# Graph attention, then top-2 mixture-of-experts feed-forward, each with layernorm and residual

A Trainium2 kernel in raw Bass, and a series of changes to it. Each change is traced through the code, then its result is given.

The kernel walks 16 blocks of 512 tokens, and each block has 44 numbered preparation steps (attention, second layernorm, router) and 22 chunks of 128 hidden units computed for all experts and weighted by gates. `over_blocks` gives every compute engine the same interleaving: chunk c of block b, step 22 + c of block b + 1, step c of block b + 2, after a lead-in that runs block 0's preparation and steps 0 to 21 of block 1's. PE fills eight PSUM banks, ScalarE does most copies, Silu and exponentials, DVE the reductions, gating and most low halves, Pool the hidden products, the masking and `w2_lo`, and SP the DMAs. Matrix operands of the router and experts are split into a coarse and a fine fp32r half, and `split_product` sums three of the four products. Counting semaphores order every handover between engines, with thresholds computed from the block and chunk number.

## The reference

~~~python
import numpy as np
import jax
import jax.numpy as jnp
def _softmax(x, axis=-1):
    return jax.nn.softmax(x, axis=axis)
def _gelu(x):
    return jax.nn.gelu(x, approximate=True)
def _silu(x):
    return jax.nn.silu(x)
def _sigmoid(x):
    return jax.nn.sigmoid(x)
def _layernorm(x, axis=-1, eps=1e-05):
    m = jnp.mean(x, axis=axis, keepdims=True)
    v = jnp.var(x, axis=axis, keepdims=True)
    return (x - m) / jnp.sqrt(v + eps)
def _scatter_add(tgt, idx, src, axis=0):
    return tgt.at[idx].add(src)
def _segment_sum(src, seg, n):
    return jax.ops.segment_sum(src, seg, n)
kernel_name = 'mk_adj_ffn_d1_adj_r2_36823b'
def setup_inputs(seed: int=0):
    np.random.seed(seed)
    _w = jnp.asarray
    def _rec_inputs():
        import jax
        import jax.numpy as jnp
        _gk = jax.random.key(seed)
        x = -0.0002928 + 1 * jax.random.normal(jax.random.fold_in(_gk, 1), (128, 64, 128), jnp.float32)
        _a = jax.random.bernoulli(jax.random.fold_in(_gk, 2), 0.125, (64, 64))
        _a = jnp.logical_or(_a, jnp.swapaxes(_a, -1, -2))
        _a = jnp.logical_or(_a, jnp.eye(64, dtype=bool))
        adj = _a.astype(jnp.int32)
        return (x, adj)
    x, adj = _rec_inputs()
    def _L0_gnn_setup():
        import jax, jax.numpy as jnp
        import numpy as np
        ALPHA = 0.2
        NEG_INF = -1000000000000.0
        key = jax.random.key(seed)
        k1, k2, k3, k4, k5 = jax.random.split(key, 5)
        B, N, C_in, C_out = (8, 1024, 128, 128)
        inp = jax.random.normal(k1, (B, N, C_in), dtype=jnp.float32)
        adj = jax.random.randint(k2, (N, N), 0, 2, dtype=jnp.int32)
        limit = 1.414 * np.sqrt(6.0 / (C_in + C_out))
        W1 = jax.random.uniform(k3, (C_in, C_out), jnp.float32, -limit, limit)
        W2 = jax.random.uniform(k4, (C_in, C_out), jnp.float32, -limit, limit)
        W3 = jax.random.uniform(k5, (C_in, C_out), jnp.float32, -limit, limit)
        return {'inp': inp, 'adj': adj, 'W1': W1, 'W2': W2, 'W3': W3}
    _L0_gnn_all = _L0_gnn_setup()
    _L0_gnn_in = {k: v for k, v in _L0_gnn_all.items() if k in ('W1', 'W2', 'W3')}
    del _L0_gnn_all
    def _L0_ffn_setup():
        import jax, jax.numpy as jnp
        import numpy as np
        N_EXPERTS = 8
        TOP_K = 2
        key = jax.random.key(seed)
        ks = jax.random.split(key, 5)
        B, T, C, E, H = (8, 1024, 128, 8, 341)
        scale = 1.0 / np.sqrt(C)
        return {'x': jax.random.normal(ks[0], (B, T, C), dtype=jnp.float32), 'router_w': jax.random.normal(ks[1], (E, C), dtype=jnp.float32) * scale, 'w1': jax.random.normal(ks[2], (E, H, C), dtype=jnp.float32) * scale, 'w2': jax.random.normal(ks[3], (E, C, H), dtype=jnp.float32) * (1.0 / np.sqrt(H)), 'w3': jax.random.normal(ks[4], (E, H, C), dtype=jnp.float32) * scale}
    _L0_ffn_all = _L0_ffn_setup()
    _L0_ffn_in = {k: v for k, v in _L0_ffn_all.items() if k in ('router_w', 'w1', 'w2', 'w3')}
    del _L0_ffn_all
    return {'x': x, 'adj': adj, 'L0_gnn_W1': _L0_gnn_in['W1'], 'L0_gnn_W2': _L0_gnn_in['W2'], 'L0_gnn_W3': _L0_gnn_in['W3'], 'L0_ffn_router_w': _L0_ffn_in['router_w'], 'L0_ffn_w1': _L0_ffn_in['w1'], 'L0_ffn_w2': _L0_ffn_in['w2'], 'L0_ffn_w3': _L0_ffn_in['w3']}
def reference(x, adj, L0_gnn_W1, L0_gnn_W2, L0_gnn_W3, L0_ffn_router_w, L0_ffn_w1, L0_ffn_w2, L0_ffn_w3):
    import jax
    import jax.numpy as jnp
    def _L0_gnn_ref(inp, adj, W1, W2, W3):
        import jax, jax.numpy as jnp
        import numpy as np
        ALPHA = 0.2
        NEG_INF = -1000000000000.0
        h1 = jnp.einsum('bnc,cd->bnd', inp, W1)
        h2 = jnp.einsum('bnc,cd->bnd', inp, W2)
        h3 = jnp.einsum('bnc,cd->bnd', inp, W3)
        e = jnp.einsum('bnd,bmd->bnm', h1, h2)
        e = jax.nn.leaky_relu(e, ALPHA)
        e = jnp.where(adj[None, :, :] > 0, e, NEG_INF)
        attention = jax.nn.softmax(e, axis=-1)
        h_prime = jnp.einsum('bnm,bmd->bnd', attention, h3)
        return jax.nn.relu(h_prime)
    def _L0_ffn_ref(x, router_w, w1, w2, w3):
        import jax, jax.numpy as jnp
        import numpy as np
        N_EXPERTS = 8
        TOP_K = 2
        B, T, C = x.shape
        flat = x.reshape(-1, C)
        logits = flat @ router_w.T
        probs = jax.nn.softmax(logits, axis=-1)
        topk_probs, topk_idx = jax.lax.top_k(probs, TOP_K)
        topk_probs = topk_probs / (jnp.sum(topk_probs, axis=-1, keepdims=True) + 1e-09)
        onehot = jax.nn.one_hot(topk_idx, N_EXPERTS, dtype=flat.dtype)
        gates = jnp.einsum('nk,nke->ne', topk_probs, onehot)
        h1 = jnp.einsum('nc,ehc->neh', flat, w1)
        h3 = jnp.einsum('nc,ehc->neh', flat, w3)
        h = jax.nn.silu(h1) * h3
        y = jnp.einsum('neh,ech->nec', h, w2)
        out = jnp.einsum('ne,nec->nc', gates, y)
        return out.reshape(B, T, C)
    x = x + _L0_gnn_ref(_layernorm(x, axis=-1), adj, L0_gnn_W1, L0_gnn_W2, L0_gnn_W3)
    x = x + _L0_ffn_ref(_layernorm(x, axis=-1), L0_ffn_router_w, L0_ffn_w1, L0_ffn_w2, L0_ffn_w3)
    return x
_drawn_inputs = setup_inputs
def setup_inputs(seed=0):
    import zlib
    import numpy as np
    out = dict(_drawn_inputs(seed))
    spreads = {}
    factors = {}
    for name, (base, spread) in spreads.items():
        noise = np.random.default_rng([zlib.crc32(name.encode()), seed]).standard_normal(out[name].shape)
        drawn = base * np.exp(spread * noise) if base else spread * noise
        out[name] = jnp.asarray(drawn.astype(out[name].dtype))
    for name, factor in factors.items():
        out[name] = (out[name] * factor).astype(out[name].dtype)
    return out
~~~

## The kernel

This version passes the check below.

~~~python
from contextlib import ExitStack
import concourse.bass as bass
from concourse import mybir
BATCH, N, C = 128, 64, 128
E, H = 8, 341
P = 128
T = BATCH * N
BT = 512
NB = T // BT
TI = BT // P
FULL = H // P
REST = H - FULL * P
PURE = E * FULL
MIXED = -(-E * REST // P)
CH = PURE + MIXED
LAG = 4
ALPHA, NEG, EPS, TOP_EPS = 0.2, 1e12, 1e-5, 1e-9
TINY = 2.0 ** -126
SEGMENTS = []
for _k in range(MIXED):
    _p = 0
    while _p < P:
        _e = min((_k * P + _p) // REST, E - 1)
        _end = P if _e == E - 1 else min(P, (_e + 1) * REST - _k * P)
        SEGMENTS.append((_k, _p, _end, _e))
        _p = _end
SOON = 2
LATE_DMAS = 1 + len(SEGMENTS)
IDLE = range(29, 34)
HEAD = 18
def kernel_body(nc, x, adj, gnn_w1T, gnn_w2T, gnn_w3, routerT, w1T, w3T, w2, outT):
    fp32, fp32r, i32 = mybir.dt.float32, mybir.dt.float32r, mybir.dt.int32
    ALU, ACT, X = mybir.AluOpType, mybir.ActivationFunctionType, mybir.AxisListType.X
    PE, DVE, SCA, POOL, SP = nc.tensor, nc.vector, nc.scalar, nc.gpsimd, nc.sync
    x_blocks = x.rearrange("(b t p) c -> p b t c", t=TI, p=P)
    gate_rows = [nc.dram_tensor(f"gate_rows{i}", (E, BT), fp32).ap() for i in range(2)]
    with ExitStack() as ctx:
        def sb(name, shape, dt=fp32):
            return ctx.enter_context(nc.sbuf_tensor(name, shape, dt))
        def pair(name, shape, dt=fp32, n=2):
            return [sb(f"{name}{i}", shape, dt) for i in range(n)]
        def bank(name):
            return ctx.enter_context(nc.psum_tensor(name, [P, BT], fp32))
        def sem(name):
            return ctx.enter_context(nc.semaphore(name))
        ident = sb("ident", [P, P])
        adj_sb = sb("adj_sb", [P, N], i32)
        mask = sb("mask", [P, TI, N])
        no_edge = sb("no_edge", [P, TI, N])
        tie = sb("tie", [P, TI, E, E])
        minus_half, eps = sb("minus_half", [P, TI]), sb("eps", [P, TI])
        g1T, g2T, g3 = sb("g1T", [P, C]), sb("g2T", [P, C]), sb("g3", [P, C])
        scores_w = sb("scores_w", [P, C])
        rw = sb("rw", [P, P])
        rw_hi, rw_lo = sb("rw_hi", [P, P], fp32r), sb("rw_lo", [P, P], fp32r)
        w1_hi, w1_lo = sb("w1_hi", [P, CH, P], fp32r), sb("w1_lo", [P, CH, P], fp32r)
        w3_hi, w3_lo = sb("w3_hi", [P, CH, P], fp32r), sb("w3_lo", [P, CH, P], fp32r)
        w2_hi, w2_lo = sb("w2_hi", [P, CH, P], fp32r), sb("w2_lo", [P, CH, P], fp32r)
        gate = pair("gate", [P, E + MIXED, BT])
        w1_in = gate[1][:, 0:6, :].rearrange("p a b -> p (a b)")[:, 0:CH * P].rearrange("p (c k) -> p c k", k=P)
        w3_in = gate[1][:, 6:12, :].rearrange("p a b -> p (a b)")[:, 0:CH * P].rearrange("p (c k) -> p c k", k=P)
        w2_in = gate[0][:, E:E + 6, :].rearrange("p a b -> p (a b)")[:, 0:CH * P].rearrange("p (c k) -> p c k", k=P)
        x_in = pair("x_in", [P, TI, C])
        stats = sb("stats", [P, TI, 6])
        apart, squares = sb("apart", [P, TI]), sb("squares", [P, TI])
        mean, var_eps, rstd = sb("mean", [P, TI]), sb("var_eps", [P, TI]), sb("rstd", [P, TI])
        xn = sb("xn", [P, TI, C])
        xnT = sb("xnT", [P, BT])
        qT = sb("qT", [P, BT])
        v = sb("v", [P, TI, C])
        small_e = sb("small_e", [P, TI, N])
        scores = sb("scores", [P, TI, N])
        row_max = sb("row_max", [P, TI])
        probs = sb("probs", [P, TI, P])
        row_sum = sb("row_sum", [P, TI])
        row_scale = sb("row_scale", [P, TI])
        probsT = sb("probsT", [P, TI, P])
        att = sb("att", [P, TI, C])
        x2 = pair("x2", [P, TI, C])
        mean2, var_eps2, rstd2 = sb("mean2", [P, TI]), sb("var_eps2", [P, TI]), sb("rstd2", [P, TI])
        xn2 = sb("xn2", [P, TI, C])
        xT_hi, xT_lo = pair("xT_hi", [P, BT], fp32r), pair("xT_lo", [P, BT], fp32r)
        logitsT = sb("logitsT", [P, BT])
        logits = sb("logits", [P, TI, E])
        top = sb("top", [P, TI])
        shifted = sb("shifted", [P, TI, E])
        expo = sb("expo", [P, TI, E])
        total = sb("total", [P, TI])
        prob = sb("prob", [P, TI, E])
        above = sb("above", [P, TI, E, E])
        rank = sb("rank", [P, TI, E])
        gates = sb("gates", [P, TI, E])
        gatesT = sb("gatesT", [TI * E, P])
        act = pair("act", [P, BT])
        gated = pair("gated", [P, BT])
        hid = pair("hid", [P, BT], n=4)
        hid_hi, hid_lo = pair("hid_hi", [P, BT], fp32r, 4), pair("hid_lo", [P, BT], fp32r, 4)
        y_out = sb("y_out", [P, BT])
        h1_ps, h3_ps = [bank("h1_ps0"), bank("h1_ps1")], [bank("h3_ps0"), bank("h3_ps1")]
        y_ps = bank("y_ps")
        A, B, D = bank("att_ps0"), bank("att_ps1"), bank("router_ps")
        gnn_in, adj_in, x_arrived = sem("gnn_in"), sem("adj_in"), sem("x_arrived")
        w1_arrived, w3_arrived, w2_arrived = sem("w1_arrived"), sem("w3_arrived"), sem("w2_arrived")
        pool_step, ident_set, consts_set, masks_set = (sem(n) for n in ("pool_step", "ident_set", "consts_set", "masks_set"))
        wprod_ps, wprod_set, edges_set = sem("wprod_ps"), sem("wprod_set"), sem("edges_set")
        hi_split, lo_split_dve, lo_split_pool = sem("hi_split"), sem("lo_split_dve"), sem("lo_split_pool")
        att_step = sem("att_step")
        moments_set, rstd_set, xn_set, xT_ps, xT_set = (sem(n) for n in ("moments_set", "rstd_set", "xn_set", "xT_ps", "xT_set"))
        q_ps, q_set, v_ps, v_set, e_ps = (sem(n) for n in ("q_ps", "q_set", "v_ps", "v_set", "e_ps"))
        small_set, leaky_set, kept_set, masked_set, shifted_set = (sem(n) for n in ("small_set", "leaky_set", "kept_set", "masked_set", "shifted_set"))
        probs_set, scale_set, pT_ps, pT_set, pv_ps = (sem(n) for n in ("probs_set", "scale_set", "pT_ps", "pT_set", "pv_ps"))
        att_set, x2_set = sem("att_set"), sem("x2_set")
        router_step = sem("router_step")
        moments2_set, rstd2_set, xn2_set, x2T_ps, xhi_set = (sem(n) for n in ("moments2_set", "rstd2_set", "xn2_set", "x2T_ps", "xhi_set"))
        xlo_set, lgT_ps, lgT_set, lg_ps, lg_shifted = (sem(n) for n in ("xlo_set", "lgT_ps", "lgT_set", "lg_ps", "lg_shifted"))
        lg_exp, gates_set, gT_ps, gT_set = (sem(n) for n in ("lg_exp", "gates_set", "gT_ps", "gT_set"))
        rows_written, gate_soon, gate_late = sem("rows_written"), sem("gate_soon"), sem("gate_late")
        h1_done, h3_done, act_set, gated_set = (sem(n) for n in ("h1_done", "h3_done", "act_set", "gated_set"))
        hid_set, hhi_set, hlo_set, w2_done = (sem(n) for n in ("hid_set", "hhi_set", "hlo_set", "w2_done"))
        y_set, out_stored = sem("y_set"), sem("out_stored")
        graphs = [slice(0, N), slice(N, P)]
        def own_scores(at):
            return B[at, :].rearrange("p (t m) -> p t m", t=TI)[:, :, at]
        block = ctx.enter_context(nc.Block())
        def wait(eng, s, count):
            if not isinstance(count, int) or count > 0:
                eng.wait_ge(s, count)
        def over_blocks(eng, start, prepare, multiply, finish=None):
            def turn(b, par, chunks=True, next_block=True, block_after=True):
                for c in range(CH):
                    if chunks:
                        multiply(b, par, c)
                    if next_block:
                        prepare(b + 1, 1 - par, CH + c)
                    if block_after:
                        prepare(b + 2, par, c)
                    if chunks and finish:
                        finish(b, par, c)
            start()
            steps = [k for k in range(2 * CH) if k not in IDLE]
            for i, k in enumerate(steps):
                prepare(0, 0, k)
                if 0 <= i - HEAD < CH:
                    prepare(1, 1, i - HEAD)
            for k in range(len(steps) - HEAD, CH):
                prepare(1, 1, k)
            turn(0, 0)
            with eng.Fori(0, (NB - 4) // 2) as i:
                turn(i * 2 + 1, 1)
                turn(i * 2 + 2, 0)
            turn(NB - 3, 1)
            turn(NB - 2, 0, block_after=False)
            turn(NB - 1, 1, next_block=False, block_after=False)
        @block.sync
        def _(sp):
            def load_x(n, par):
                wait(sp, moments_set, n)
                sp.dma_start(x_in[par][:], x_blocks[:, n] if isinstance(n, int) else
                             x_blocks[:, bass.ds(n, 1)].rearrange("p b t c -> p (b t) c")).then_inc(x_arrived, 16)
            def load_gates(n, par):
                sp.wait_ge(gT_set, n + 1)
                sp.dma_start(gate_rows[par].rearrange("e (t p) -> t e p", t=TI), gatesT[:]).then_inc(rows_written, 16)
                sp.wait_ge(rows_written, n * 16 + 16)
                if isinstance(n, int) and n == 0:
                    sp.wait_ge(lo_split_dve, 3)
                    sp.wait_ge(lo_split_pool, 1)
                for e0, e1, signal in ((0, SOON, gate_soon), (SOON, E, gate_late)):
                    sp.dma_start(gate[par][:, e0:e1, :].rearrange("p e t -> p (e t)"),
                                 gate_rows[par][e0:e1].rearrange("e t -> (e t)").partition_broadcast(P)).then_inc(signal, 16)
                for k, p0, p1, e in SEGMENTS:
                    sp.dma_start(gate[par][p0:p1, E + k, :],
                                 gate_rows[par][e].partition_broadcast(p1 - p0)).then_inc(gate_late, 16)
            def store_out(n):
                sp.wait_ge(y_set, n + 1)
                sp.dma_start(outT[:, bass.ds(n * BT, BT)], y_out[:]).then_inc(out_stored, 16)
            def start():
                load_x(0, 0)
                sp.dma_start(g1T[:], gnn_w1T).then_inc(gnn_in, 16)
                sp.dma_start(g2T[:], gnn_w2T).then_inc(gnn_in, 16)
                sp.dma_start(g3[:], gnn_w3).then_inc(gnn_in, 16)
                sp.dma_start(rw[:], routerT).then_inc(gnn_in, 16)
                sp.dma_start(adj_sb[0:N, :], adj).then_inc(adj_in, 16)
                sp.dma_start(adj_sb[N:P, :], adj).then_inc(adj_in, 16)
                sp.dma_start(w1_in, w1T.rearrange("c (k h) -> c k h", h=P)).then_inc(w1_arrived, 16)
                sp.dma_start(w3_in, w3T.rearrange("c (k h) -> c k h", h=P)).then_inc(w3_arrived, 16)
                sp.dma_start(w2_in, w2.rearrange("(k h) c -> h k c", h=P)).then_inc(w2_arrived, 16)
                load_x(1, 1)
                load_x(2, 0)
                load_gates(0, 0)
            def turn(b, par, load=True, gates=True):
                if load:
                    load_x(b + 3, 1 - par)
                if not isinstance(b, int) or b > 0:
                    store_out(b - 1)
                if gates:
                    load_gates(b + 1, 1 - par)
            start()
            turn(0, 0)
            with sp.Fori(0, (NB - 4) // 2) as i:
                turn(i * 2 + 1, 1)
                turn(i * 2 + 2, 0)
            turn(NB - 3, 1, load=False)
            turn(NB - 2, 0, load=False)
            turn(NB - 1, 1, load=False, gates=False)
            store_out(NB - 1)
            sp.wait_ge(out_stored, NB * 16)
        @block.tensor
        def _(pe):
            def split_product(out, hi_w, lo_w, hi_x, lo_x, start=True, stop=True):
                PE.matmul(out, hi_w, hi_x, start=start, stop=False, skip_group_check=True)
                PE.matmul(out, hi_w, lo_x, start=False, stop=False, skip_group_check=True)
                return PE.matmul(out, lo_w, hi_x, start=False, stop=stop, skip_group_check=True)
            def prepare(n, par, k):
                if k == 5:
                    pe.wait_ge(xn_set, n + 1)
                    wait(pe, pT_set, n)
                    for t in range(TI):
                        last = PE.transpose(A[:, t * P:(t + 1) * P], xn[:, t, :], ident[:])
                    last.then_inc(xT_ps, 1)
                if k == 7:
                    pe.wait_ge(xT_set, n + 1)
                    wait(pe, att_set, n)
                    PE.matmul(B[:], scores_w[:], xnT[:], start=True, stop=True).then_inc(q_ps, 1)
                if k == 8:
                    for t in range(TI):
                        last = PE.matmul(A[:, t * P:(t + 1) * P], xnT[:, t * P:(t + 1) * P], g3[:],
                                         start=True, stop=True, skip_group_check=True)
                    last.then_inc(v_ps, 1)
                if k == 9:
                    pe.wait_ge(q_set, n + 1)
                    for t in range(TI):
                        at = slice(t * P, (t + 1) * P)
                        last = PE.matmul(B[:, at], qT[:, at], xnT[:, at], start=True, stop=True,
                                         skip_group_check=True)
                    last.then_inc(e_ps, 1)
                if k == 14:
                    pe.wait_ge(probs_set, n + 1)
                    pe.wait_ge(v_set, n + 1)
                    for t in range(TI):
                        last = PE.transpose(A[:, t * P:(t + 1) * P], probs[:, t, :], ident[:])
                    last.then_inc(pT_ps, 1)
                if k == 15:
                    pe.wait_ge(pT_set, n + 1)
                    for t in range(TI):
                        last = PE.matmul(B[:, t * P:(t + 1) * P], probsT[:, t, :], v[:, t, :],
                                         start=True, stop=True, skip_group_check=True)
                    last.then_inc(pv_ps, 1)
                if k == 23:
                    pe.wait_ge(xn2_set, n + 1)
                    wait(pe, gT_set, n)
                    for t in range(TI):
                        last = PE.transpose(D[:, t * P:(t + 1) * P], xn2[:, t, :], ident[:])
                    last.then_inc(x2T_ps, 1)
                if k == 25:
                    pe.wait_ge(xlo_set, n + 1)
                    if isinstance(n, int) and n == 0:
                        pe.wait_ge(lo_split_dve, 1)
                    split_product(D[:], rw_hi[:], rw_lo[:], xT_hi[par][:], xT_lo[par][:]).then_inc(lgT_ps, 1)
                if k == 27:
                    pe.wait_ge(lgT_set, n + 1)
                    for t in range(TI):
                        last = PE.transpose(D[:, t * P:(t + 1) * P], logitsT[:, t * P:(t + 1) * P], ident[:])
                    last.then_inc(lg_ps, 1)
                if k == 39:
                    pe.wait_ge(gates_set, n + 1)
                    PE.transpose(D[0:TI * E, 0:P], gates[:].rearrange("p t e -> p (t e)"),
                                 ident[:]).then_inc(gT_ps, 1)
            def start():
                pe.wait_ge(gnn_in, 64)
                PE.matmul(B[:, 0:C], g1T[:], g2T[:], start=True, stop=True).then_inc(wprod_ps, 1)
                pe.wait_ge(ident_set, 1)
                pe.wait_ge(wprod_set, 1)
            def multiply(b, par, c):
                g, i = b * CH + c, par * CH + c
                if c == 0:
                    pe.wait_ge(xlo_set, b + 1)
                    if isinstance(b, int) and b == 0:
                        pe.wait_ge(lo_split_dve, 3)
                wait(pe, act_set, g - 1)
                split_product(h1_ps[i % 2][:], w1_hi[:, c, :], w1_lo[:, c, :],
                              xT_hi[par][:], xT_lo[par][:]).then_inc(h1_done, 1)
                wait(pe, gated_set, g - 1)
                split_product(h3_ps[i % 2][:], w3_hi[:, c, :], w3_lo[:, c, :],
                              xT_hi[par][:], xT_lo[par][:]).then_inc(h3_done, 1)
                if c >= LAG:
                    pe.wait_ge(hlo_set, g - LAG + 1)
                    if c == LAG:
                        if isinstance(b, int) and b == 0:
                            pe.wait_ge(lo_split_pool, 1)
                        wait(pe, y_set, b)
                    split_product(y_ps[:], w2_hi[:, c - LAG, :], w2_lo[:, c - LAG, :],
                                  hid_hi[(i - LAG) % 4][:], hid_lo[(i - LAG) % 4][:],
                                  start=(c == LAG), stop=False).then_inc(w2_done, 1)
                    if c == LAG:
                        for t in range(TI):
                            PE.matmul(y_ps[:, t * P:(t + 1) * P], x2[par][:, t, :], ident[:],
                                      start=False, stop=False, skip_group_check=True)
                elif not isinstance(b, int) or b > 0:
                    tail_product(b, par, c)
            def tail_product(b, par, c):
                g, i = b * CH + c - LAG, (par * CH + c - LAG) % 4
                k = CH - LAG + c
                pe.wait_ge(hlo_set, g + 1)
                split_product(y_ps[:], w2_hi[:, k, :], w2_lo[:, k, :], hid_hi[i][:], hid_lo[i][:],
                              start=False, stop=(k == CH - 1)).then_inc(w2_done, 1)
            over_blocks(pe, start, prepare, multiply)
            for c in range(LAG):
                tail_product(NB, 0, c)
        @block.scalar
        def _(sc):
            def prepare(n, par, k):
                if k == 5:
                    sc.wait_ge(xT_ps, n + 1)
                    SCA.activation(xnT[:], A[:], ACT.Copy).then_inc(xT_set, 1)
                if k == 7:
                    sc.wait_ge(q_ps, n + 1)
                    SCA.activation(qT[:], B[:], ACT.Copy).then_inc(q_set, 1)
                if k == 9:
                    sc.wait_ge(e_ps, n + 1)
                    for at in graphs:
                        last = SCA.activation(small_e[at, :, :], own_scores(at), ACT.Copy, scale=ALPHA)
                    last.then_inc(small_set, 1)
                if k == 10:
                    sc.wait_ge(v_ps, n + 1)
                    SCA.activation(v[:].rearrange("p t c -> p (t c)"), A[:], ACT.Copy).then_inc(v_set, 1)
                if k == 12:
                    sc.wait_ge(shifted_set, n + 1)
                    for at in graphs:
                        last = SCA.activation(probs[at, :, at], scores[at, :, :], ACT.Exp)
                    last.then_inc(probs_set, 1)
                if k == 14:
                    sc.wait_ge(pT_ps, n + 1)
                    SCA.activation(probsT[:].rearrange("p t m -> p (t m)"), A[:], ACT.Copy).then_inc(pT_set, 1)
                if k == 16:
                    sc.wait_ge(pv_ps, n + 1)
                    sc.wait_ge(scale_set, n + 1)
                    for t in range(TI):
                        last = SCA.activation(att[:, t, :], B[:, t * P:(t + 1) * P], ACT.Relu,
                                              scale=row_scale[:, t:t + 1])
                    last.then_inc(att_set, 1)
                if k == 23:
                    sc.wait_ge(x2T_ps, n + 1)
                    wait(sc, h3_done, (n - 1) * CH)
                    SCA.activation(xT_hi[par][:], D[:], ACT.Copy).then_inc(xhi_set, 1)
                if k == 25:
                    sc.wait_ge(lgT_ps, n + 1)
                    SCA.activation(logitsT[:], D[:], ACT.Copy).then_inc(lgT_set, 1)
                if k == 34:
                    sc.wait_ge(lg_shifted, n + 1)
                    SCA.activation(expo[:].rearrange("p t e -> p (t e)"),
                                   shifted[:].rearrange("p t e -> p (t e)"), ACT.Exp).then_inc(lg_exp, 1)
                if k == 40:
                    sc.wait_ge(gT_ps, n + 1)
                    wait(sc, rows_written, n * 16)
                    SCA.activation(gatesT[:], D[0:TI * E, 0:P], ACT.Copy).then_inc(gT_set, 1)
                if isinstance(n, int) and n == 0 and k in WEIGHTS_AT:
                    w_in, hi, arrived = WEIGHTS_AT[k]
                    sc.wait_ge(arrived, 16)
                    SCA.activation(hi[:], w_in, ACT.Copy).then_inc(hi_split, 1)
            EXPONENTIALS_AT = 12
            WEIGHTS_AT = {7: (w1_in, w1_hi, w1_arrived), 14: (w3_in, w3_hi, w3_arrived),
                          16: (w2_in, w2_hi, w2_arrived)}
            def coarse(g, i):
                sc.wait_ge(hid_set, g + 1)
                wait(sc, w2_done, g - 3)
                SCA.activation(hid_hi[i % 4][:], hid[i % 4][:], ACT.Copy).then_inc(hhi_set, 1)
            def start():
                sc.wait_ge(wprod_ps, 1)
                SCA.activation(scores_w[:], B[:, 0:C], ACT.Copy).then_inc(wprod_set, 1)
                SCA.activation(rw_hi[:], rw[:], ACT.Copy).then_inc(hi_split, 1)
            def multiply(b, par, c):
                g, i = b * CH + c, par * CH + c
                if c == LAG and (not isinstance(b, int) or b > 0):
                    result(b - 1)
                sc.wait_ge(h1_done, g + 1)
                wait(sc, hid_set, g - 1)
                SCA.activation(act[i % 2][:], h1_ps[i % 2][:], ACT.Silu).then_inc(act_set, 1)
                if c != EXPONENTIALS_AT and (not isinstance(g, int) or g > 0):
                    coarse(g - 1, i - 1)
            def finish(b, par, c):
                if c == EXPONENTIALS_AT:
                    coarse(b * CH + c - 1, par * CH + c - 1)
            def result(n):
                sc.wait_ge(w2_done, n * CH + CH)
                wait(sc, out_stored, n * 16)
                SCA.activation(y_out[:], y_ps[:], ACT.Copy).then_inc(y_set, 1)
            over_blocks(sc, start, prepare, multiply, finish)
            coarse(NB * CH - 1, 2 * CH - 1)
            result(NB - 1)
        @block.vector
        def _(dve):
            ATT_STEPS, ROUTER_STEPS = 6, 16
            def att(instruction, n, j):
                instruction.then_inc(att_step, 1)
                dve.wait_ge(att_step, n * ATT_STEPS + j)
            def router(instruction, n, j):
                instruction.then_inc(router_step, 1)
                dve.wait_ge(router_step, n * ROUTER_STEPS + j)
            def even_odd(source):
                for t in range(TI):
                    last = DVE.bn_stats(stats[:, t, :], source[:, t, :])
                return last
            def moments(mean, var_eps, step, n):
                DVE.tensor_tensor(mean[:], stats[:, :, 1], stats[:, :, 4], ALU.add)
                DVE.tensor_tensor(apart[:], stats[:, :, 1], stats[:, :, 4], ALU.subtract)
                step(DVE.tensor_tensor(squares[:], stats[:, :, 2], stats[:, :, 5], ALU.add), n, 2)
                DVE.tensor_scalar(mean[:], mean[:], 0.5, None, ALU.mult)
                step(DVE.tensor_tensor(apart[:], apart[:], apart[:], ALU.mult), n, 3)
                step(DVE.scalar_tensor_tensor(squares[:], apart[:], C / 4, squares[:], ALU.mult, ALU.add), n, 4)
                return DVE.tensor_scalar(var_eps[:], squares[:], 1 / C, EPS, ALU.mult, ALU.add)
            def normalise(out, source, mean, rstd, tiles):
                for t in tiles:
                    last = DVE.tensor_scalar(out[:, t, :], source[:, t, :], mean[:, t:t + 1],
                                             rstd[:, t:t + 1], ALU.subtract, ALU.mult)
                return last
            def per_token(a, m):
                return a[:].unsqueeze(2).broadcast_to([P, TI, m])
            def prepare(n, par, k):
                if k == 1:
                    dve.wait_ge(x_arrived, n * 16 + 16)
                    even_odd(x_in[par]).then_inc(att_step, 1)
                if k == 2:
                    dve.wait_ge(att_step, n * ATT_STEPS + 1)
                    moments(mean, var_eps, att, n).then_inc(moments_set, 1)
                if k == 3:
                    dve.wait_ge(rstd_set, n + 1)
                    wait(dve, xT_ps, n)
                    normalise(xn, x_in[par], mean, rstd, (0, 1))
                if k == 4:
                    normalise(xn, x_in[par], mean, rstd, (2, 3)).then_inc(xn_set, 1)
                    if isinstance(n, int) and n == 0:
                        constants()
                if k == 9:
                    dve.wait_ge(small_set, n + 1)
                    for at in graphs:
                        last = DVE.tensor_tensor(scores[at, :, :], own_scores(at), small_e[at, :, :], ALU.max)
                    last.then_inc(leaky_set, 1)
                if k == 11:
                    dve.wait_ge(masked_set, n + 1)
                    att(DVE.reduce_max(row_max[:], scores[:], axis=X), n, 5)
                    DVE.tensor_tensor(scores[:], scores[:], per_token(row_max, N), ALU.subtract).then_inc(shifted_set, 1)
                if k == 13:
                    dve.wait_ge(probs_set, n + 1)
                    att(DVE.reduce_sum(row_sum[:], probs[:], axis=X), n, 6)
                    DVE.reciprocal(row_scale[:], row_sum[:]).then_inc(scale_set, 1)
                if k == 18:
                    dve.wait_ge(x2_set, n + 1)
                    even_odd(x2[par]).then_inc(router_step, 1)
                if k == 19:
                    dve.wait_ge(router_step, n * ROUTER_STEPS + 1)
                    moments(mean2, var_eps2, router, n).then_inc(moments2_set, 1)
                if k == 20:
                    dve.wait_ge(rstd2_set, n + 1)
                    wait(dve, x2T_ps, n)
                    normalise(xn2, x2[par], mean2, rstd2, (0, 1))
                if k == 21:
                    normalise(xn2, x2[par], mean2, rstd2, (2, 3)).then_inc(xn2_set, 1)
                if k == 23:
                    dve.wait_ge(xhi_set, n + 1)
                    DVE.tensor_tensor(xT_lo[par][:], D[:], xT_hi[par][:].bitcast(fp32),
                                      ALU.subtract).then_inc(xlo_set, 1)
                if k == 28:
                    dve.wait_ge(lg_ps, n + 1)
                    router(DVE.tensor_copy(logits[:], D[:].rearrange("p (t e) -> p t e", t=TI)[:, :, 0:E]), n, 5)
                    router(DVE.reduce_max(top[:], logits[:], axis=X), n, 6)
                    DVE.tensor_tensor(shifted[:], logits[:], per_token(top, E), ALU.subtract).then_inc(lg_shifted, 1)
                if k == 35:
                    dve.wait_ge(lg_exp, n + 1)
                    router(DVE.reduce_sum(total[:], expo[:], axis=X), n, 7)
                    router(DVE.reciprocal(top[:], total[:]), n, 8)
                    router(DVE.tensor_tensor(prob[:], expo[:], per_token(top, E), ALU.mult), n, 9)
                this = prob[:].unsqueeze(3).broadcast_to([P, TI, E, E])
                other = prob[:].unsqueeze(2).broadcast_to([P, TI, E, E])
                if k == 36:
                    router(DVE.tensor_tensor(above[:], other, this, ALU.subtract), n, 10)
                    DVE.tensor_tensor(above[:], above[:], tie[:], ALU.is_gt).then_inc(router_step, 1)
                if k == 37:
                    dve.wait_ge(router_step, n * ROUTER_STEPS + 11)
                    router(DVE.reduce_sum(rank[:], above[:], axis=X), n, 12)
                    router(DVE.scalar_tensor_tensor(gates[:], rank[:], 1.5, prob[:], ALU.is_lt, ALU.mult), n, 13)
                if k == 38:
                    router(DVE.reduce_sum(total[:], gates[:], axis=X), n, 14)
                    router(DVE.tensor_scalar_add(total[:], total[:], TOP_EPS), n, 15)
                    router(DVE.reciprocal(top[:], total[:]), n, 16)
                    DVE.tensor_tensor(gates[:], gates[:], per_token(top, E), ALU.mult).then_inc(gates_set, 1)
                if isinstance(n, int) and n == 0 and k in (11, 15):
                    w_in, hi, lo, count = {11: (w1_in, w1_hi, w1_lo, 2), 15: (w3_in, w3_hi, w3_lo, 3)}[k]
                    dve.wait_ge(hi_split, count)
                    DVE.tensor_tensor(lo[:], w_in, hi[:].bitcast(fp32), ALU.subtract).then_inc(lo_split_dve, 1)
            def fine(g, i):
                dve.wait_ge(hhi_set, g + 1)
                DVE.tensor_tensor(hid_lo[i % 4][:], hid[i % 4][:], hid_hi[i % 4][:].bitcast(fp32),
                                  ALU.subtract).then_inc(hlo_set, 1)
            def start():
                pass
            def constants():
                dve.wait_ge(adj_in, 32)
                DVE.tensor_scalar(mask[:], adj_sb[:].unsqueeze(1).broadcast_to([P, TI, N]), 0.0, None,
                                  ALU.is_gt).then_inc(edges_set, 1)
                dve.wait_ge(edges_set, 1)
                DVE.tensor_scalar(no_edge[:], mask[:], -1.0, NEG, ALU.add, ALU.mult)
                DVE.memset(probs[:], 0.0).then_inc(masks_set, 1)
                dve.wait_ge(hi_split, 1)
                DVE.tensor_tensor(rw_lo[:], rw[:], rw_hi[:].bitcast(fp32), ALU.subtract).then_inc(lo_split_dve, 1)
                dve.wait_ge(consts_set, 1)
            def multiply(b, par, c):
                g, i = b * CH + c, par * CH + c
                weight = c // FULL if c < PURE else E + c - PURE
                if c == 0:
                    dve.wait_ge(gate_soon, b * 16 + 16)
                if c == SOON * FULL:
                    dve.wait_ge(gate_late, (b + 1) * (16 * LATE_DMAS))
                dve.wait_ge(h3_done, g + 1)
                wait(dve, hid_set, g - 1)
                DVE.tensor_tensor(gated[i % 2][:], h3_ps[i % 2][:], gate[par][:, weight, :],
                                  ALU.mult).then_inc(gated_set, 1)
                if not isinstance(g, int) or g > 1:
                    fine(g - 2, i - 2)
            over_blocks(dve, start, prepare, multiply)
            for k in (2, 1):
                fine(NB * CH - k, 2 * CH - k)
        @block.gpsimd
        def _(pool):
            def prepare(n, par, k):
                if k == 2:
                    pool.wait_ge(moments_set, n + 1)
                    POOL.tensor_tensor(rstd[:], var_eps[:], minus_half[:], ALU.pow).then_inc(rstd_set, 1)
                if k == 10:
                    if isinstance(n, int) and n == 0:
                        pool.wait_ge(masks_set, 1)
                    pool.wait_ge(leaky_set, n + 1)
                    POOL.tensor_tensor(scores[:], scores[:], mask[:], ALU.mult).then_inc(kept_set, 1)
                    pool.wait_ge(kept_set, n + 1)
                    POOL.tensor_tensor(scores[:], scores[:], no_edge[:], ALU.add).then_inc(masked_set, 1)
                if k == 17:
                    pool.wait_ge(att_set, n + 1)
                    wait(pool, w2_done, (n - 2) * CH + 2 if not isinstance(n, int) or n >= 2 else 0)
                    POOL.tensor_tensor(x2[par][:], x_in[par][:], att[:], ALU.add).then_inc(x2_set, 1)
                if k == 19:
                    pool.wait_ge(moments2_set, n + 1)
                    POOL.tensor_tensor(rstd2[:], var_eps2[:], minus_half[:], ALU.pow).then_inc(rstd2_set, 1)
                if isinstance(n, int) and n == 0 and k == 19:
                    pool.wait_ge(hi_split, 4)
                    POOL.tensor_tensor(w2_lo[:], w2_in, w2_hi[:].bitcast(fp32), ALU.subtract).then_inc(lo_split_pool, 1)
            def start():
                POOL.memset(ident[:], 0.0).then_inc(pool_step, 1)
                pool.wait_ge(pool_step, 1)
                POOL.affine_select(out=ident[:], in_=ident[:], compare_op=ALU.not_equal, fill=1.0, base=0,
                                   pattern=[[-1, P]], channel_multiplier=1).then_inc(ident_set, 1)
                POOL.memset(tie[:], -TINY).then_inc(pool_step, 1)
                pool.wait_ge(pool_step, 2)
                POOL.affine_select(out=tie[:], in_=tie[:], compare_op=ALU.is_gt, fill=0.0, base=0,
                                   pattern=[[0, TI], [1, E], [-1, E]], channel_multiplier=0).then_inc(consts_set, 1)
                POOL.memset(minus_half[:], -0.5).then_inc(pool_step, 1)
                pool.wait_ge(pool_step, 3)
            def multiply(b, par, c):
                g, i = b * CH + c, par * CH + c
                pool.wait_ge(act_set, g + 1)
                pool.wait_ge(gated_set, g + 1)
                wait(pool, hlo_set, g - 3)
                POOL.tensor_tensor(hid[i % 4][:], act[i % 2][:], gated[i % 2][:], ALU.mult).then_inc(hid_set, 1)
            over_blocks(pool, start, prepare, multiply)
def hidden_order():
    whole = [e * H + k for e in range(E) for k in range(FULL * P)]
    rest = [e * H + FULL * P + k for e in range(E) for k in range(REST)]
    return whole + rest
def kernel(x, adj, L0_gnn_W1, L0_gnn_W2, L0_gnn_W3, L0_ffn_router_w, L0_ffn_w1, L0_ffn_w2, L0_ffn_w3):
    import numpy as np
    import concourse.bacc as bacc
    from concourse.bass_utils import run_bass_kernel_spmd
    def a(v):
        return np.asarray(v)
    order = hidden_order()
    pad = CH * P - len(order)
    router = np.pad(a(L0_ffn_router_w).T, ((0, 0), (0, P - E)))
    w1T = np.pad(a(L0_ffn_w1).reshape(E * H, C)[order].T, ((0, 0), (0, pad)))
    w3T = np.pad(a(L0_ffn_w3).reshape(E * H, C)[order].T, ((0, 0), (0, pad)))
    w2 = np.pad(a(L0_ffn_w2).transpose(0, 2, 1).reshape(E * H, C)[order], ((0, pad), (0, 0)))
    given = {
        "x_dram": a(x).reshape(T, C), "adj_dram": a(adj), "gnn_w1T_dram": a(L0_gnn_W1).T,
        "gnn_w2T_dram": a(L0_gnn_W2).T, "gnn_w3_dram": a(L0_gnn_W3), "router_dram": router,
        "w1T_dram": w1T, "w3T_dram": w3T, "w2_dram": w2,
    }
    given = {k: np.ascontiguousarray(v) for k, v in given.items()}
    nc = bacc.Bacc("TRN2", target_bir_lowering=False, num_devices=1)
    args = [nc.dram_tensor(k, v.shape, mybir.dt.from_np(v.dtype), kind="ExternalInput").ap()
            for k, v in given.items()]
    args.append(nc.dram_tensor("outT_dram", (C, T), mybir.dt.float32, kind="ExternalOutput").ap())
    kernel_body(nc, *args)
    got = run_bass_kernel_spmd(nc, [given], core_ids=[0]).results[0]["outT_dram"]
    return np.ascontiguousarray(got.T).reshape(BATCH, N, C)
~~~

## The check

Each version is built for the chip and then run in the instruction-level simulator with its race detector on. The run must end, and the outputs must be finite and agree with the reference within bounds. A version can fail by a data race (a PSUM bank conflict among them), a semaphore race, a deadlock, NaN or inf, wrong values, a read of memory that it has not written, or a refusal by the build. The simulator fills memory that was never written with NaN and refuses most reads of bytes that still belong to an earlier tile.

## Change 1, to the kernel above

~~~diff
--- before.py
+++ after.py
@@ -27,7 +27,8 @@
 SOON = 2
 LATE_DMAS = 1 + len(SEGMENTS)
 IDLE = range(29, 34)
-HEAD = 18
+HEAD = 21
+EARLY = (18, 20)
 def kernel_body(nc, x, adj, gnn_w1T, gnn_w2T, gnn_w3, routerT, w1T, w3T, w2, outT):
     fp32, fp32r, i32 = mybir.dt.float32, mybir.dt.float32r, mybir.dt.int32
     ALU, ACT, X = mybir.AluOpType, mybir.ActivationFunctionType, mybir.AxisListType.X
@@ -126,25 +127,28 @@
             if not isinstance(count, int) or count > 0:
                 eng.wait_ge(s, count)
         def over_blocks(eng, start, prepare, multiply, finish=None):
-            def turn(b, par, chunks=True, next_block=True, block_after=True):
+            def turn(b, par, begun=0, next_block=True, block_after=True):
                 for c in range(CH):
-                    if chunks:
+                    if c >= begun:
                         multiply(b, par, c)
                     if next_block:
                         prepare(b + 1, 1 - par, CH + c)
                     if block_after:
                         prepare(b + 2, par, c)
-                    if chunks and finish:
+                    if finish:
                         finish(b, par, c)
-            start()
+            if start:
+                start()
             steps = [k for k in range(2 * CH) if k not in IDLE]
             for i, k in enumerate(steps):
                 prepare(0, 0, k)
                 if 0 <= i - HEAD < CH:
                     prepare(1, 1, i - HEAD)
             for k in range(len(steps) - HEAD, CH):
+                if k in EARLY:
+                    multiply(0, 0, EARLY.index(k))
                 prepare(1, 1, k)
-            turn(0, 0)
+            turn(0, 0, begun=len(EARLY))
             with eng.Fori(0, (NB - 4) // 2) as i:
                 turn(i * 2 + 1, 1)
                 turn(i * 2 + 2, 0)
@@ -357,13 +361,12 @@
                     w_in, hi, arrived = WEIGHTS_AT[k]
                     sc.wait_ge(arrived, 16)
                     SCA.activation(hi[:], w_in, ACT.Copy).then_inc(hi_split, 1)
-            EXPONENTIALS_AT = 12
-            WEIGHTS_AT = {7: (w1_in, w1_hi, w1_arrived), 14: (w3_in, w3_hi, w3_arrived),
+            WEIGHTS_AT = {7: (w1_in, w1_hi, w1_arrived), 12: (w3_in, w3_hi, w3_arrived),
                           16: (w2_in, w2_hi, w2_arrived)}
             def coarse(g, i):
                 sc.wait_ge(hid_set, g + 1)
                 wait(sc, w2_done, g - 3)
-                SCA.activation(hid_hi[i % 4][:], hid[i % 4][:], ACT.Copy).then_inc(hhi_set, 1)
+                SCA.activation(hid_hi[i % 4][:], hid[i % 2][:], ACT.Copy).then_inc(hhi_set, 1)
             def start():
                 sc.wait_ge(wprod_ps, 1)
                 SCA.activation(scores_w[:], B[:, 0:C], ACT.Copy).then_inc(wprod_set, 1)
@@ -375,16 +378,13 @@
                 sc.wait_ge(h1_done, g + 1)
                 wait(sc, hid_set, g - 1)
                 SCA.activation(act[i % 2][:], h1_ps[i % 2][:], ACT.Silu).then_inc(act_set, 1)
-                if c != EXPONENTIALS_AT and (not isinstance(g, int) or g > 0):
+                if not isinstance(g, int) or g > 0:
                     coarse(g - 1, i - 1)
-            def finish(b, par, c):
-                if c == EXPONENTIALS_AT:
-                    coarse(b * CH + c - 1, par * CH + c - 1)
             def result(n):
                 sc.wait_ge(w2_done, n * CH + CH)
                 wait(sc, out_stored, n * 16)
                 SCA.activation(y_out[:], y_ps[:], ACT.Copy).then_inc(y_set, 1)
-            over_blocks(sc, start, prepare, multiply, finish)
+            over_blocks(sc, start, prepare, multiply)
             coarse(NB * CH - 1, 2 * CH - 1)
             result(NB - 1)
         @block.vector
@@ -491,8 +491,6 @@
                 dve.wait_ge(hhi_set, g + 1)
                 DVE.tensor_tensor(hid_lo[i % 4][:], hid[i % 4][:], hid_hi[i % 4][:].bitcast(fp32),
                                   ALU.subtract).then_inc(hlo_set, 1)
-            def start():
-                pass
             def constants():
                 dve.wait_ge(adj_in, 32)
                 DVE.tensor_scalar(mask[:], adj_sb[:].unsqueeze(1).broadcast_to([P, TI, N]), 0.0, None,
@@ -516,7 +514,7 @@
                                   ALU.mult).then_inc(gated_set, 1)
                 if not isinstance(g, int) or g > 1:
                     fine(g - 2, i - 2)
-            over_blocks(dve, start, prepare, multiply)
+            over_blocks(dve, None, prepare, multiply)
             for k in (2, 1):
                 fine(NB * CH - k, 2 * CH - k)
         @block.gpsimd
@@ -539,7 +537,7 @@
                 if k == 19:
                     pool.wait_ge(moments2_set, n + 1)
                     POOL.tensor_tensor(rstd2[:], var_eps2[:], minus_half[:], ALU.pow).then_inc(rstd2_set, 1)
-                if isinstance(n, int) and n == 0 and k == 19:
+                if isinstance(n, int) and n == 1 and k == 2:
                     pool.wait_ge(hi_split, 4)
                     POOL.tensor_tensor(w2_lo[:], w2_in, w2_hi[:].bitcast(fp32), ALU.subtract).then_inc(lo_split_pool, 1)
             def start():
~~~

The change starts chunks 0 and 1 of block 0 inside the lead-in, makes `coarse` read `hid[i % 2]` with no deferred call, and moves the `w3_hi` and `w2_lo` splits. Two things are to be checked: whether `hid_hi` and `hid_lo` still represent each chunk's `hid` without a race, and whether the later `lo_split_pool` increment lets `load_gates(0, 0)` and the early `multiply` calls proceed.

Pool writes `hid[i % 4]` and `fine` subtracts from `hid[i % 4]`, but `coarse` now copies `hid[i % 2]`. For `i % 4` of 2 or 3 that slot holds chunk g-2, complete once `hid_set` is g+1. Its next writer is Pool's chunk g+2, which waits for `act_set` at g+3; that Silu follows `coarse(g)` on ScalarE, a strict FIFO by the Trainium skill's page "PSUM — Partial Sum Buffer". So there is no race. `hid_lo` is `hid` minus whatever `hid_hi` holds, so the pair still sums to `hid` within the rounding of `hid_lo` to fp32r. That rounding and the omitted product of `w2_lo` and `hid_lo` grow, both losses of rounding size that feed no selection.

ScalarE brings `hi_split` to 4 by block 0's step 16. Pool's `w2_lo` stands at block 1's step 2, i = 23, behind `moments_set` 2, whose input `load_x(1, 1)` precedes `load_gates(0, 0)` on SP. The latter waits for `gT_set` anyway, raised at i = 35. The second loop covers k = 18 to 21, so chunks 0 and 1 each run once, after every count they need.

Verdict: it passes the check.

Result: the version passed the check.

## Change 2, to the kernel above

~~~diff
--- before.py
+++ after.py
@@ -384,7 +384,7 @@
                 sc.wait_ge(w2_done, n * CH + CH)
                 wait(sc, out_stored, n * 16)
                 SCA.activation(y_out[:], y_ps[:], ACT.Copy).then_inc(y_set, 1)
-            over_blocks(sc, start, prepare, multiply, finish)
+            over_blocks(sc, start, prepare, multiply)
             coarse(NB * CH - 1, 2 * CH - 1)
             result(NB - 1)
         @block.vector
@@ -428,8 +428,6 @@
                     normalise(xn, x_in[par], mean, rstd, (0, 1))
                 if k == 4:
                     normalise(xn, x_in[par], mean, rstd, (2, 3)).then_inc(xn_set, 1)
-                    if isinstance(n, int) and n == 0:
-                        constants()
                 if k == 9:
                     dve.wait_ge(small_set, n + 1)
                     for at in graphs:
@@ -455,7 +453,7 @@
                     normalise(xn2, x2[par], mean2, rstd2, (0, 1))
                 if k == 21:
                     normalise(xn2, x2[par], mean2, rstd2, (2, 3)).then_inc(xn2_set, 1)
-                if k == 23:
+                if k == 22:
                     dve.wait_ge(xhi_set, n + 1)
                     DVE.tensor_tensor(xT_lo[par][:], D[:], xT_hi[par][:].bitcast(fp32),
                                       ALU.subtract).then_inc(xlo_set, 1)
~~~

The change stops passing `finish` to the scalar engine's `over_blocks`, removes the call to `constants()`, and moves the `xT_lo` subtraction from step 23 to step 22. Two things are to be checked: whether every chunk still gets its `coarse` copy and `hhi_set` increment, and whether `mask`, `no_edge`, `probs`, `rw_lo` and `masks_set` are set before their first use.

In ScalarE's `multiply`, the test `c != EXPONENTIALS_AT` leaves out `coarse` at c = 12, and only `finish` issued that call. `over_blocks(sc, start, prepare, multiply)` now passes none, so `hhi_set` rises 21 times per block instead of 22. That is a fault, but its place is chunk 12 inside `turn(0, 0)`, after the whole lead-in.

`constants()` is still defined but no line calls it. It alone writes `mask`, `no_edge`, `rw_lo` and the zeros of `probs`, and its memset holds the only `then_inc(masks_set, 1)`. Pool's step 10 of block 0 begins with `pool.wait_ge(masks_set, 1)`, and the count stays 0.

Pool therefore never raises `masked_set`. DVE's step 11 waits for `masked_set` 1 and never raises `shifted_set`. ScalarE's step 12 waits for `shifted_set` 1 and never raises `probs_set`, on which PE's step 14 waits. SP waits for `moments_set` 2, which lies behind DVE's step 11. All five stop in the lead-in, before any chunk, so the missing `coarse` is never reached.

Verdict: it deadlocks.

Result: the version deadlocked.

~~~text
DeadlockException: Deadlock detected!
simulate(): machine quiescent with 21 timeline(s) still parked — deadlock:
  core 0 I-2267: parked on SemWait { wait: SyncWait { sync_type: semaphore, id: 131, ant_name: Some("shifted_set"), wait_mode: sem_ge_imm, wait_value: Some(1), wait_reg: None }, receive_overhead_ns: 8 }
  core 0 I-2268: parked on DeviceAcquire { device: Engine { engine: Activation, component: WAIT_STAGE }, role: OTHER, parts: DeviceParts { mask: 65535, mode: 0 } }
  core 0 I-2270: parked on DeviceAcquire { device: Engine { engine: Activation, component: WAIT_STAGE }, role: OTHER, parts: DeviceParts { mask: 65535, mode: 0 } }
  core 0 I-2272: parked on DeviceAcquire { device: Engine { engine: Activation, component: WAIT_STAGE }, role: OTHER, parts: DeviceParts { mask: 65535, mode: 0 } }
[cut]
~~~

## Change 3, on top of change 1

~~~diff
--- before.py
+++ after.py
@@ -27,7 +27,7 @@
 SOON = 2
 LATE_DMAS = 1 + len(SEGMENTS)
 IDLE = range(29, 34)
-HEAD = 21
+HEAD = 18
 EARLY = (18, 20)
 def kernel_body(nc, x, adj, gnn_w1T, gnn_w2T, gnn_w3, routerT, w1T, w3T, w2, outT):
     fp32, fp32r, i32 = mybir.dt.float32, mybir.dt.float32r, mybir.dt.int32
@@ -361,12 +361,13 @@
                     w_in, hi, arrived = WEIGHTS_AT[k]
                     sc.wait_ge(arrived, 16)
                     SCA.activation(hi[:], w_in, ACT.Copy).then_inc(hi_split, 1)
-            WEIGHTS_AT = {7: (w1_in, w1_hi, w1_arrived), 12: (w3_in, w3_hi, w3_arrived),
+            EXPONENTIALS_AT = 12
+            WEIGHTS_AT = {7: (w1_in, w1_hi, w1_arrived), 14: (w3_in, w3_hi, w3_arrived),
                           16: (w2_in, w2_hi, w2_arrived)}
             def coarse(g, i):
                 sc.wait_ge(hid_set, g + 1)
                 wait(sc, w2_done, g - 3)
-                SCA.activation(hid_hi[i % 4][:], hid[i % 2][:], ACT.Copy).then_inc(hhi_set, 1)
+                SCA.activation(hid_hi[i % 4][:], hid[i % 4][:], ACT.Copy).then_inc(hhi_set, 1)
             def start():
                 sc.wait_ge(wprod_ps, 1)
                 SCA.activation(scores_w[:], B[:, 0:C], ACT.Copy).then_inc(wprod_set, 1)
@@ -378,13 +379,16 @@
                 sc.wait_ge(h1_done, g + 1)
                 wait(sc, hid_set, g - 1)
                 SCA.activation(act[i % 2][:], h1_ps[i % 2][:], ACT.Silu).then_inc(act_set, 1)
-                if not isinstance(g, int) or g > 0:
+                if c != EXPONENTIALS_AT and (not isinstance(g, int) or g > 0):
                     coarse(g - 1, i - 1)
+            def finish(b, par, c):
+                if c == EXPONENTIALS_AT:
+                    coarse(b * CH + c - 1, par * CH + c - 1)
             def result(n):
                 sc.wait_ge(w2_done, n * CH + CH)
                 wait(sc, out_stored, n * 16)
                 SCA.activation(y_out[:], y_ps[:], ACT.Copy).then_inc(y_set, 1)
-            over_blocks(sc, start, prepare, multiply)
+            over_blocks(sc, start, prepare, multiply, finish)
             coarse(NB * CH - 1, 2 * CH - 1)
             result(NB - 1)
         @block.vector
~~~

The change sets `HEAD` to 18 while keeping `EARLY`, restores the deferred `coarse` call and the `w3_hi` split at step 14, and makes `coarse` read `hid[i % 4]`. Two things are to be checked: whether `multiply` runs exactly once for each of chunks 0 and 1 of block 0, and whether `finish` supplies the `coarse` copy that `multiply` omits at `EXPONENTIALS_AT`.

`steps` holds 44 - 5 = 39 entries. With `HEAD` at 18 the first loop prepares block 1's steps 0 to 20, and the second covers `range(39 - 18, 22)`, which is k = 21 alone. The test `if k in EARLY` stands only in that second loop, and `EARLY` names 18 and 20. `turn(0, 0, begun=len(EARLY))` skips c = 0 and 1. Chunks 0 and 1 of block 0 are multiplied zero times, on every engine.

`finish` is passed for ScalarE again. At c = 12 it calls `coarse(b * CH + c - 1, ...)`, the chunk that `multiply` leaves out, before chunk 13 calls `coarse` for chunk 12. That place holds.

The first chunk to run is therefore chunk 2. PE's `wait(pe, act_set, g - 1)` asks for 1 while `act_set` is 0. Only ScalarE's Silu raises it, and ScalarE's `sc.wait_ge(h1_done, g + 1)` asks for 3 while `h1_done` is 0, because PE is held before its first `h1_ps` product. DVE waits for `h3_done` 3 and Pool for `act_set` 3. The circle between PE and ScalarE cannot open.

Verdict: it deadlocks.

Result: the version deadlocked.

~~~text
DeadlockException: Deadlock detected!
simulate(): machine quiescent with 40 timeline(s) still parked — deadlock:
  core 0 I-2298: parked on SemWait { wait: SyncWait { sync_type: semaphore, id: 157, ant_name: Some("h1_done"), wait_mode: sem_ge_imm, wait_value: Some(3), wait_reg: None }, receive_overhead_ns: 4 }
  core 0 I-324: parked on DeviceAcquire { device: Engine { engine: PE, component: WAIT_STAGE }, role: OTHER, parts: DeviceParts { mask: 65535, mode: 0 } }
  core 0 I-324: parked on SemWait { wait: SyncWait { sync_type: semaphore, id: 159, ant_name: Some("act_set"), wait_mode: sem_ge_imm, wait_value: Some(1), wait_reg: None }, receive_overhead_ns: 29 }
  core 0 I-325: parked on DeviceAcquire { device: Engine { engine: PE, component: WAIT_STAGE }, role: OTHER, parts: DeviceParts { mask: 65535, mode: 0 } }
[cut]
~~~

## Change 4, on top of change 1

~~~diff
--- before.py
+++ after.py
@@ -361,12 +361,13 @@
                     w_in, hi, arrived = WEIGHTS_AT[k]
                     sc.wait_ge(arrived, 16)
                     SCA.activation(hi[:], w_in, ACT.Copy).then_inc(hi_split, 1)
-            WEIGHTS_AT = {7: (w1_in, w1_hi, w1_arrived), 12: (w3_in, w3_hi, w3_arrived),
+            EXPONENTIALS_AT = 12
+            WEIGHTS_AT = {7: (w1_in, w1_hi, w1_arrived), 14: (w3_in, w3_hi, w3_arrived),
                           16: (w2_in, w2_hi, w2_arrived)}
             def coarse(g, i):
                 sc.wait_ge(hid_set, g + 1)
                 wait(sc, w2_done, g - 3)
-                SCA.activation(hid_hi[i % 4][:], hid[i % 2][:], ACT.Copy).then_inc(hhi_set, 1)
+                SCA.activation(hid_hi[i % 4][:], hid[i % 4][:], ACT.Copy).then_inc(hhi_set, 1)
             def start():
                 sc.wait_ge(wprod_ps, 1)
                 SCA.activation(scores_w[:], B[:, 0:C], ACT.Copy).then_inc(wprod_set, 1)
@@ -378,13 +379,16 @@
                 sc.wait_ge(h1_done, g + 1)
                 wait(sc, hid_set, g - 1)
                 SCA.activation(act[i % 2][:], h1_ps[i % 2][:], ACT.Silu).then_inc(act_set, 1)
-                if not isinstance(g, int) or g > 0:
+                if c != EXPONENTIALS_AT and (not isinstance(g, int) or g > 0):
                     coarse(g - 1, i - 1)
+            def finish(b, par, c):
+                if c == EXPONENTIALS_AT:
+                    coarse(b * CH + c - 1, par * CH + c - 1)
             def result(n):
                 sc.wait_ge(w2_done, n * CH + CH)
                 wait(sc, out_stored, n * 16)
                 SCA.activation(y_out[:], y_ps[:], ACT.Copy).then_inc(y_set, 1)
-            over_blocks(sc, start, prepare, multiply)
+            over_blocks(sc, start, prepare, multiply, finish)
             coarse(NB * CH - 1, 2 * CH - 1)
             result(NB - 1)
         @block.vector
~~~

The change makes `coarse` read `hid[i % 4]`, defers one `coarse` call per block to `finish`, and moves the `w3_hi` split to step 14. Two things are to be checked: whether `hhi_set` rises once per chunk, in order and without blocking `fine`, and whether `hi_split` still reaches each count after the split that the count stands for.

ScalarE's `multiply` calls `coarse(g - 1, i - 1)` for every chunk after the first, except at c = 12, where `finish` calls it for chunk 11 of the block; `coarse(NB * CH - 1, ...)` closes the list. That makes 352 calls in chunk order. The deferred call stands behind step 34 of block b+1 and step 12 of block b+2, which wait for DVE's steps 28 and 11, issued at c = 6 and c = 11. `fine` for chunk 11 is in DVE's chunk 13, after both steps, so the two sides form no circle. `coarse` now reads `hid[i % 4]`, and Pool rewrites that slot four chunks on, after `hlo_set` shows `fine` done and with it `coarse`.

All `hi_split` increments come from ScalarE in order: `rw_hi` in `start`, `w1_hi` at step 7, `w3_hi` at 14, `w2_hi` at 16. DVE waits for 1 at step 4, 2 at step 11 and 3 at step 15; Pool waits for 4 at block 1's step 2. Step 14 first needs `pT_ps` 1, from PE's step 14, which waits only for ScalarE's steps 10 and 12. Each count stands for its split.

Verdict: it passes the check.

Result: the version passed the check.

## Change 5, on top of change 4

~~~diff
--- before.py
+++ after.py
@@ -27,7 +27,7 @@
 SOON = 2
 LATE_DMAS = 1 + len(SEGMENTS)
 IDLE = range(29, 34)
-HEAD = 21
+HEAD = 20
 EARLY = (18, 20)
 def kernel_body(nc, x, adj, gnn_w1T, gnn_w2T, gnn_w3, routerT, w1T, w3T, w2, outT):
     fp32, fp32r, i32 = mybir.dt.float32, mybir.dt.float32r, mybir.dt.int32
~~~

The change lowers `HEAD` from 21 to 20, so block 1's preparation starts one step earlier against block 0's, with `EARLY` unchanged. Two things are to be checked: whether `x_in` and `stats` are free of block 0's readers when block 1's steps reach them, and whether the lead-in loops call `multiply` once for every chunk that `turn(0, 0, begun=len(EARLY))` skips.

Block 1's step k now runs at i = 20 + k, after block 0's step of the same i. Its `bn_stats` comes at i = 21, when DVE has issued step 19, the last reader of block 0's `stats`. Block 1 reads `x_in[1]`. `x_in[0]` is reloaded after `moments_set` 2, from DVE at i = 22; DVE's step 18 had waited for `x2_set` 1, so Pool's read was complete. Both buffers are free.

The second loop covers `range(39 - 20, 22)`, k = 19 to 21. Of `EARLY = (18, 20)` only 20 occurs there, so `multiply(0, 0, 1)` runs and `multiply(0, 0, 0)` does not. `turn` still skips both.

PE computes chunk 1, which brings `h1_done` and `h3_done` to 1, and goes on to block 1's step 23, where it waits for `xn2_set` 2. DVE in chunk 1 waits for `h3_done` at g + 1 = 2. PE's next `h3_done` is chunk 2, behind its wait; DVE's second `xn2_set` is block 1's step 21, behind its own. ScalarE waits for `h1_done` 2 and Pool for `act_set` 2. The machine stops.

Verdict: it deadlocks.

Result: the version deadlocked.

~~~text
DeadlockException: Deadlock detected!
simulate(): machine quiescent with 9 timeline(s) still parked — deadlock:
  Core 0: PE waits for DVE, DVE waits for PE.
  The program has branches, so an instruction said to be still to come may never run.
  Core 0: PE is stuck at I-324 (EventSemaphore, just before kernel.py:256): xn2_set (Sem142) is 1 and must be >= 2. DVE I-3524 (TensorScalarPtr, kernel.py:417) would add 1, but comes 5 instructions after I-3518, where DVE is stuck; 4 more instructions would add to it.
  Core 0: DVE is stuck at I-3518 (TensorTensor, kernel.py:517): h3_done (Sem158) is 1 and must be >= 2. PE I-336 (Matmult, kernel.py:216) would add 1, but comes 10 instructions after I-324, where PE is stuck; 129 more instructions would add to it.
[cut]
~~~

## Change 6, on top of change 4

~~~diff
--- before.py
+++ after.py
@@ -24,11 +24,12 @@
         _end = P if _e == E - 1 else min(P, (_e + 1) * REST - _k * P)
         SEGMENTS.append((_k, _p, _end, _e))
         _p = _end
+RESIDUAL_AT = 9
 SOON = 2
 LATE_DMAS = 1 + len(SEGMENTS)
 IDLE = range(29, 34)
 HEAD = 21
-EARLY = (18, 20)
+EARLY = (18, 20, 21)
 def kernel_body(nc, x, adj, gnn_w1T, gnn_w2T, gnn_w3, routerT, w1T, w3T, w2, outT):
     fp32, fp32r, i32 = mybir.dt.float32, mybir.dt.float32r, mybir.dt.int32
     ALU, ACT, X = mybir.AluOpType, mybir.ActivationFunctionType, mybir.AxisListType.X
@@ -97,6 +98,7 @@
         hid = pair("hid", [P, BT], n=4)
         hid_hi, hid_lo = pair("hid_hi", [P, BT], fp32r, 4), pair("hid_lo", [P, BT], fp32r, 4)
         y_out = sb("y_out", [P, BT])
+        residual = sb("residual", [P, BT])
         h1_ps, h3_ps = [bank("h1_ps0"), bank("h1_ps1")], [bank("h3_ps0"), bank("h3_ps1")]
         y_ps = bank("y_ps")
         A, B, D = bank("att_ps0"), bank("att_ps1"), bank("router_ps")
@@ -118,6 +120,7 @@
         rows_written, gate_soon, gate_late = sem("rows_written"), sem("gate_soon"), sem("gate_late")
         h1_done, h3_done, act_set, gated_set = (sem(n) for n in ("h1_done", "h3_done", "act_set", "gated_set"))
         hid_set, hhi_set, hlo_set, w2_done = (sem(n) for n in ("hid_set", "hhi_set", "hlo_set", "w2_done"))
+        residual_ps, residual_set, y_read = sem("residual_ps"), sem("residual_set"), sem("y_read")
         y_set, out_stored = sem("y_set"), sem("out_stored")
         graphs = [slice(0, N), slice(N, P)]
         def own_scores(at):
@@ -140,14 +143,13 @@
             if start:
                 start()
             steps = [k for k in range(2 * CH) if k not in IDLE]
-            for i, k in enumerate(steps):
-                prepare(0, 0, k)
-                if 0 <= i - HEAD < CH:
+            for i in range(HEAD + CH):
+                if i < len(steps):
+                    prepare(0, 0, steps[i])
+                if i >= HEAD:
+                    if i - HEAD in EARLY:
+                        multiply(0, 0, EARLY.index(i - HEAD))
                     prepare(1, 1, i - HEAD)
-            for k in range(len(steps) - HEAD, CH):
-                if k in EARLY:
-                    multiply(0, 0, EARLY.index(k))
-                prepare(1, 1, k)
             turn(0, 0, begun=len(EARLY))
             with eng.Fori(0, (NB - 4) // 2) as i:
                 turn(i * 2 + 1, 1)
@@ -267,6 +269,7 @@
                     last.then_inc(lg_ps, 1)
                 if k == 39:
                     pe.wait_ge(gates_set, n + 1)
+                    wait(pe, residual_set, n)
                     PE.transpose(D[0:TI * E, 0:P], gates[:].rearrange("p t e -> p (t e)"),
                                  ident[:]).then_inc(gT_ps, 1)
             def start():
@@ -291,16 +294,20 @@
                     if c == LAG:
                         if isinstance(b, int) and b == 0:
                             pe.wait_ge(lo_split_pool, 1)
-                        wait(pe, y_set, b)
+                        wait(pe, y_read, b)
                     split_product(y_ps[:], w2_hi[:, c - LAG, :], w2_lo[:, c - LAG, :],
                                   hid_hi[(i - LAG) % 4][:], hid_lo[(i - LAG) % 4][:],
                                   start=(c == LAG), stop=False).then_inc(w2_done, 1)
-                    if c == LAG:
-                        for t in range(TI):
-                            PE.matmul(y_ps[:, t * P:(t + 1) * P], x2[par][:, t, :], ident[:],
-                                      start=False, stop=False, skip_group_check=True)
                 elif not isinstance(b, int) or b > 0:
                     tail_product(b, par, c)
+                if c == RESIDUAL_AT:
+                    if isinstance(b, int) and b == NB - 1:
+                        pe.wait_ge(gT_set, NB)
+                    else:
+                        pe.wait_ge(lg_shifted, b + 2)
+                    for t in range(TI):
+                        last = PE.transpose(D[:, t * P:(t + 1) * P], x2[par][:, t, :], ident[:])
+                    last.then_inc(residual_ps, 1)
             def tail_product(b, par, c):
                 g, i = b * CH + c - LAG, (par * CH + c - LAG) % 4
                 k = CH - LAG + c
@@ -376,6 +383,10 @@
                 g, i = b * CH + c, par * CH + c
                 if c == LAG and (not isinstance(b, int) or b > 0):
                     result(b - 1)
+                if c == RESIDUAL_AT + 1:
+                    sc.wait_ge(residual_ps, b + 1)
+                    wait(sc, y_set, b)
+                    SCA.activation(residual[:], D[:], ACT.Copy).then_inc(residual_set, 1)
                 sc.wait_ge(h1_done, g + 1)
                 wait(sc, hid_set, g - 1)
                 SCA.activation(act[i % 2][:], h1_ps[i % 2][:], ACT.Silu).then_inc(act_set, 1)
@@ -387,7 +398,7 @@
             def result(n):
                 sc.wait_ge(w2_done, n * CH + CH)
                 wait(sc, out_stored, n * 16)
-                SCA.activation(y_out[:], y_ps[:], ACT.Copy).then_inc(y_set, 1)
+                SCA.activation(y_out[:], y_ps[:], ACT.Copy).then_inc(y_read, 1)
             over_blocks(sc, start, prepare, multiply, finish)
             coarse(NB * CH - 1, 2 * CH - 1)
             result(NB - 1)
@@ -536,7 +547,7 @@
                     POOL.tensor_tensor(scores[:], scores[:], no_edge[:], ALU.add).then_inc(masked_set, 1)
                 if k == 17:
                     pool.wait_ge(att_set, n + 1)
-                    wait(pool, w2_done, (n - 2) * CH + 2 if not isinstance(n, int) or n >= 2 else 0)
+                    wait(pool, residual_ps, n - 1)
                     POOL.tensor_tensor(x2[par][:], x_in[par][:], att[:], ALU.add).then_inc(x2_set, 1)
                 if k == 19:
                     pool.wait_ge(moments2_set, n + 1)
@@ -561,7 +572,14 @@
                 pool.wait_ge(gated_set, g + 1)
                 wait(pool, hlo_set, g - 3)
                 POOL.tensor_tensor(hid[i % 4][:], act[i % 2][:], gated[i % 2][:], ALU.mult).then_inc(hid_set, 1)
+                if c == LAG + 1 and (not isinstance(b, int) or b > 0):
+                    add_residual(b - 1)
+            def add_residual(n):
+                pool.wait_ge(y_read, n + 1)
+                pool.wait_ge(residual_set, n + 1)
+                POOL.tensor_tensor(y_out[:], y_out[:], residual[:], ALU.add).then_inc(y_set, 1)
             over_blocks(pool, start, prepare, multiply)
+            add_residual(NB - 1)
 def hidden_order():
     whole = [e * H + k for e in range(E) for k in range(FULL * P)]
     rest = [e * H + FULL * P + k for e in range(E) for k in range(REST)]
~~~

The change replaces the residual matmuls into `y_ps` with transposes into `D`, a copy to `residual` and a Pool addition into `y_out`, and starts three chunks early through one merged loop. Two things are to be checked: whether each use of `D` ends before the residual transposes or gate transpose overwrite it, and whether `y_read`, `residual_set` and `y_set` order every access to `y_out` and `residual`.

In turn b, PE writes `D` for block b+1 at c = 1, 3 and 5; DVE's step 28 reads it at c = 6, waits for that copy, then raises `lg_shifted` to b+2. The residual transposes at c = 9 wait for this count. ScalarE copies `D` at c = 10 and raises `residual_set` to b+1, for which the gate transpose at c = 17 waits. Step 23 of block b+2 waits for `gT_set` b+2. Block 15 waits for `gT_set` 16, the last router read of `D`.

At c = 4 `result(b - 1)` fills `y_out` after `out_stored` (b-1)*16 and raises `y_read` to b. Pool at c = 5 waits for it and for `residual_set` b, adds, and raises `y_set` to b. SP's store and ScalarE's next write of `residual` wait for `y_set` b. Pool's next write to an `x2` slot waits for `residual_ps` n-1.

The merged loop runs chunks 0, 1 and 2 at i = 39, 41 and 42, and `begun` is 3. PE's c = 4 waits for `y_read` from the head of ScalarE's c = 4, which itself waits only for PE's c = 3 and an earlier store. The other new counts come from an earlier c or turn, so no circle forms.

Verdict: it passes the check.

Result: the version passed the check.
